# A change to a kernel

A Trainium2 kernel in raw Bass. Each change is traced through the code before it is run; then its result is given, and at the end why.

## The inputs

From the reference program:

~~~python
kernel_name = 'mk_decoder_preln_d1_seqx_r8_6e700e'
~~~

The reference program's inputs, by name, type and shape:

~~~text
x: float32 [2, 512, 128]
ctx_768: float32 [2, 77, 96]
L0_attn_W_qkv: float32 [384, 128]
L0_attn_W_o: float32 [128, 128]
L0_xattn_Wq: float32 [128, 128]
L0_xattn_bq: float32 [128]
L0_xattn_Wk: float32 [96, 128]
L0_xattn_bk: float32 [128]
L0_xattn_Wv: float32 [96, 128]
L0_xattn_bv: float32 [128]
L0_xattn_W1: float32 [128, 256]
L0_xattn_b1: float32 [256]
L0_xattn_W2: float32 [256, 128]
L0_xattn_b2: float32 [128]
L0_ffn_gate_w: float32 [128, 8]
L0_ffn_w1: float32 [8, 128, 512]
L0_ffn_w2: float32 [8, 512, 128]
~~~

## The kernel

This version passes the check below. Parts that the changes do not touch are left out, as marked.

~~~python
from contextlib import ExitStack
import numpy as np
import concourse.bass as bass
from concourse import mybir
F32 = mybir.dt.float32
BF16 = mybir.dt.bfloat16
F32R = mybir.dt.float32r
ALU = mybir.AluOpType
ACT = mybir.ActivationFunctionType
AX = mybir.AxisListType
P = 128
B, S, C, H = 2, 512, 128, 16
HD = C // H
NT = S // P
M, CT = 77, 96
MP = 80
E, CAP, FF = 8, 2 * S // 8, 512
NC = FF // P
G = 4
NG = H // G
SCALE = float(np.float32(HD ** -0.5))
EPS = 1e-5
PARTS = 3
SLOT_ROWS = PARTS * PARTS * HD
ALIBI = SLOT_ROWS
MAXROW = P - 2
VW = 32
def max_units(kind):
    if kind == "cross":
        return [(t, tuple(range(G)), M) for t in range(NT)]
    return ([(3, (h,), 4 * P) for h in range(G)] + [(2, (h,), 3 * P) for h in range(G)]
            + [(1, (0, 1), 2 * P), (1, (2, 3), 2 * P), (0, (0, 1, 2, 3), P)])
def exp_units(kind):
    if kind == "cross":
        return [(S * h, S, [(h, 0, 0, 0)]) for h in range(G)]
    units = []
    for a in (0, 2):
        for h in (a, a + 1):
            units.append((2 * S * h, S, [(h, 0, 0, 0)]))
            units.append((2 * S * h + S, S, [(h, 1, 0, 1), (h, 3, 3 * P, 3)]))
        units.append((2 * S * G + S * (a // 2), S, [(a, 2, 0, 2), (a + 1, 2, 2 * P, 2)]))
    return units
def together(*streams):
    clocks, places, merged = [0.0] * len(streams), [0] * len(streams), []
    while any(p < len(st) for p, st in zip(places, streams)):
        _, i = min((c, i) for i, c in enumerate(clocks) if places[i] < len(streams[i]))
        weight, entry = streams[i][places[i]]
        merged.append((weight, entry))
        clocks[i] += weight
        places[i] += 1
    return merged
def schedule():
    def maxima(n):
        return [(0.6, ("max", n, i)) for i in range(len(max_units(KIND(n))))] + [(1.0, ("negmax", n)), (0, ("negrow", n))]
    def finish(n):
        return [(0.9, ("values", n, j)) for j in range(NT if KIND(n) == "self" else 1)] \
            + [(0.6, ("values_out", n)), (1.2, ("output", n))]
    def step(n, ahead=()):
        entries = []
        add = entries.append
        exp = [("scores", n, i) for i in range(len(exp_units(KIND(n))))]
        mx = [("max", m, i) for m in ahead for i in range(len(max_units(KIND(m))))]
        n_slots = max(len(exp), len(mx))
        chunks = [entry for _, entry in finish(n - 1)] if n not in FIRST else []
        for i in range(n_slots):
            if i < len(exp):
                add((W_SLOT, exp[i]))
            for _ in range(-(-len(mx) // (n_slots - i))):
                add((0 if i < len(exp) else W_SLOT, mx.pop(0)))
                m, last = entries[-1][1][1:]
                if last == len(max_units(KIND(m))) - 1:
                    add((0, ("negmax", m)))
                    pending.append((m, i))
            if pending and (pending[0][1] + 2 == i or pending[0][1] > i >= 1):
                add((0, ("negrow", pending.pop(0)[0])))
            if chunks and i >= (3 if n_slots > 6 else 1):
                add((0, chunks.pop(0)))
        entries.extend((W_SLOT / 2, c) for c in chunks)
        return entries
    pending = []
    W_SLOT = 0.85
    def tail(b):
        return [(1.6, ("onT", b)), (2.4, ("residual", b)), (2.0, ("norm", b)), (1.8, ("xnT", 1, b)), (4, ("q2", b))]
    def mlp(b):
        return [(1.6, ("onT", B + b)), (1.8, ("hidden", b, 0)), (1.8, ("hidden", b, 1)), (3.4, ("mlp", b)),
                (2.0, ("norm", B + b)), (1.8, ("xnT", 2, b)), (2.2, ("gate", b)), (1.2, ("probs", b)),
                (1.5, ("choice", b))]
    def selection(b):
        return [(1.4, ("top", b, r)) for r in range(ROUNDS)] + [(1.6, ("slots", b)), (1, ("slotsT", b))]
    def experts(b):
        first, last = b * E, (b + 1) * E
        entries = [("choose", first), ("gather", first), ("turn", first), ("choose", first + 1)]
        for k in range(first, last):
            entries.append(("experts_hidden", k))
            if k + 1 < last:
                entries.append(("gather", k + 1))
            if k > first:
                entries.append(("combine", k - 1))
            entries.append(("experts_out", k))
            if k + 1 < last:
                entries.append(("turn", k + 1))
            if k + 2 < last:
                entries.append(("choose", k + 2))
        entries += [("combine", last - 1), ("finish", b)]
        return [(W_EXPERT / 6, entry) for entry in entries]
    W_EXPERT = 4.0
    order = maxima(0) + maxima(1)
    order += step(0, [2]) + step(1, [3]) + step(2, [4]) + step(3, [5]) + step(4, [6])
    order += together(step(5, [7]) + step(6) + step(7, [8, 9]), tail(0))
    order += step(8, [10])
    order += together(step(9, [11]) + step(10) + step(11) + finish(11), tail(1))
    order += together(maxima(12) + maxima(13) + step(12, [14]) + step(13, [15]) + step(14) + step(15) + finish(15)
                      + mlp(1), mlp(0) + selection(0))
    order += together(experts(0), selection(1))
    order += experts(1)
    return [entry for _, entry in order]
GROUPS = [("self", b, g) for b in range(B) for g in range(NG)] + [("cross", b, g) for b in range(B) for g in range(NG)]
NGR = len(GROUPS)
ROUNDS = CAP // 8
FIRST = (0, 12)
def KIND(n):
    return GROUPS[n][0]
MX_FIRST, ST_FIRST = [0], [0]
for _kind, _, _ in GROUPS:
    MX_FIRST.append(MX_FIRST[-1] + len(max_units(_kind)))
    ST_FIRST.append(ST_FIRST[-1] + len(exp_units(_kind)))
def play(handlers):
    for what, *args in schedule():
        if what in handlers:
            handlers[what](*args)
def decoder_block(nc, x, first, ctxw, late, rows, k_fixed, q_fixed, k2_fixed, mw1, mw2, out):
    MXB, STB = 3, 3
    ctx = ExitStack()
    with ctx:
        def sb(name, shape, dt=F32):
            return ctx.enter_context(nc.sbuf_tensor(name, shape, dt))
        def sem(name):
            return ctx.enter_context(nc.semaphore(name))
        def cut(tile, *widths):
            at, res = 0, []
            for w in widths:
                res.append(tile[:, at:at + w])
                at += w
            return res
        ps = [ctx.enter_context(nc.psum_tensor(f"bank{i}", [P, 512], F32)) for i in range(8)]
        mx_banks = [ps[2], ps[3], ps[6]]
# ... lines 147 to 158 left out
        wqkvT_sb, ident_sb = cut(first_sb, 3 * C, C)
        ctxw_sb = sb("ctxw_sb", [CT, 2 * C + B * MP])
        wk_sb, wv_sb, ctxT_sb = cut(ctxw_sb, C, C, B * MP)
        late_sb = sb("late_sb", [P, 7 * C + 4 + E])
        woT_sb, wq_sb, w1_sb, w2_sb, iota_sb, b1_sb, bq_sb, bk_sb, gw_sb = cut(late_sb, C, C, 2 * C, 2 * C, C, 2, 1, 1, E)
        rows_sb = sb("rows_sb", [P, 2 * C])
        bv_sb, b2_sb = rows_sb[0:M, 0:C], rows_sb[:, C:2 * C]
        identb = sb("identb", [P, P], BF16)
        maskb = sb("maskb", [P, P], BF16)
        full = [sb(f"full{i}", [P, S]) for i in range(2)]
        rest = [sb(f"rest{i}", [P, S]) for i in range(2)]
        qparts = [sb(f"qparts{i}", [P, PARTS, S], BF16) for i in range(2)]
        kparts = [sb(f"kparts{i}", [P, PARTS, S], BF16) for i in range(2)]
        Qs = [sb(f"Qs{b}", [P, H, S], BF16) for b in range(B)]
        Ks = [sb(f"Ks{b}", [P, H, S], BF16) for b in range(B)]
        K2s = sb("K2s", [P, H, B * MP], BF16)
        Vs = [sb(f"Vs{b}", [P, NT, H, VW]) for b in range(B)]
        V2s = sb("V2s", [M, B, H, VW])
        prob = [sb(f"prob{i}", [P, 5 * 2 * S]) for i in range(2)]
        nmax = [sb(f"nmax{i}", [P, NT, G]) for i in range(2)]
        nmp = [sb(f"nmp{i}", [P, NT, 2, G], BF16) for i in range(2)]
        nmT = [sb(f"nmT{i}", [2 * G, S], BF16) for i in range(2)]
        oT = [sb(f"oT{i}", [P, S]) for i in range(2)]
        rden = sb("rden", [P, NT, G])
        on = [sb(f"on{b}", [P, NT, C]) for b in range(B)]
        onT = sb("onT", [P, S])
        mw1_sb = Ks[0][:].rearrange("p h s -> p (h s)").bitcast(F32).rearrange("p (e f) -> p e f", e=E)
        mw2_sb = Ks[1][:].rearrange("p h s -> p (h s)").bitcast(F32).rearrange("p (e c n) -> p e c n", e=E, c=NC)
        q32 = [Qs[b][:].rearrange("p h s -> p (h s)").bitcast(F32) for b in range(B)]
        h1 = [q32[b][:, 0:2 * S].rearrange("p (j s) -> p j s", j=2) for b in range(B)]
        work, sel, slot = ([q32[b][0:E, i * S:(i + 1) * S] for b in range(B)] for i in (2, 3, 4))
# ... lines 190 to 203 left out
        q_scr = [nc.dram_tensor(f"q_scr{i}", (PARTS, HD * H, S), BF16, kind="Internal").ap() for i in range(2 * B)]
        k_scr = [nc.dram_tensor(f"k_scr{b}", (PARTS, HD * H, S), BF16, kind="Internal").ap() for b in range(B)]
        k2_scr = nc.dram_tensor("k2_scr", (PARTS, HD * H, B * MP), BF16, kind="Internal").ap()
# ... lines 207 to 209 left out
        s_late = sem("s_late")
        s_moew = sem("s_moew")
        s_const = sem("s_const")
        s_fixed = [sem(f"s_fixed{b}") for b in range(B)]
        s_fixed2 = sem("s_fixed2")
        s_vpad = sem("s_vpad")
        s_dve = sem("s_dve")
# ... lines 217 to 220 left out
        s_xn = sem("s_xn")
        s_xnTp = sem("s_xnTp")
        s_xnT = sem("s_xnT")
        s_qp = sem("s_qp")
        s_kp = sem("s_kp")
        s_vp = sem("s_vp")
        s_qfull = sem("s_qfull")
        s_kfull = sem("s_kfull")
        s_qparts = sem("s_qparts")
        s_kparts = sem("s_kparts")
        s_qscr = sem("s_qscr")
        s_kscr = sem("s_kscr")
        s_qstack = [sem(f"s_qstack{i}") for i in range(2 * B)]
        s_kstack = [sem(f"s_kstack{i}") for i in range(B + 1)]
        s_v = sem("s_v")
        s_v2 = sem("s_v2")
        s_mx = sem("s_mx")
        s_mxfree = sem("s_mxfree")
        s_nmp = sem("s_nmp")
        s_nmTp = sem("s_nmTp")
        s_nmT = sem("s_nmT")
        s_nmrow = [sem(f"s_nmrow{i}") for i in range(2)]
        s_st = sem("s_st")
        s_exp = sem("s_exp")
# ... lines 245 to 279 left out
        s_out = sem("s_out")
        q_banks, k_banks, v_banks = (ps[4], ps[7]), (ps[5], ps[0], ps[5]), (ps[6], ps[1], ps[6])
        block = ctx.enter_context(nc.Block())
        @block.sync
        def _(sp):
            def stack_q(i, b):
                sp.wait_ge(s_qparts, i + 1)
                sp.dma_start(q_scr[i].rearrange("p c s -> c p s"), qparts[i % 2][:]).then_inc(s_qscr, 16)
                sp.wait_ge(s_qscr, 16 * (i + 1))
                rows = PARTS * HD
                if i >= B:
                    sp.wait_ge(s_st, ST_FIRST[NG * (b + 1)])
                for p in range(PARTS):
                    src = q_scr[i][p].rearrange("(d h) s -> d (h s)", d=HD).unsqueeze(0).to_broadcast([PARTS, HD, H * S])
                    sp.dma_start(Qs[b][rows * p:rows * p + rows].rearrange("p h s -> p (h s)"), src)\
                        .then_inc(s_qstack[i], 16)
            def stack_k(i, tile, scr, buf, width):
                sp.wait_ge(s_kparts, i + 1)
                sp.dma_start(scr.rearrange("p c s -> c p s"), buf[:, :, 0:width]).then_inc(s_kscr, 16)
                sp.wait_ge(s_kscr, 16 * (i + 1))
                rows = PARTS * HD
                src = scr.rearrange("p (d h) s -> (p d) (h s)", d=HD)
                for r in range(PARTS):
                    sp.dma_start(tile[rows * r:rows * r + rows].rearrange("p h s -> p (h s)"), src)\
                        .then_inc(s_kstack[i], 16)
            xv = x.rearrange("b (t p) c -> p b t c", p=P)
            sp.dma_start(x_sb[:, 0], xv[:, 0]).then_inc(s_x[0], 16)
            sp.dma_start(first_sb[:], first).then_inc(s_first, 16)
            sp.dma_start(x_sb[:, 1], xv[:, 1]).then_inc(s_x[1], 16)
            sp.dma_start(ctxw_sb[:], ctxw).then_inc(s_ctxw, 16)
            sp.dma_start(Ks[0][SLOT_ROWS:P], k_fixed).then_inc(s_fixed[0], 16)
            sp.dma_start(Qs[0][SLOT_ROWS:P], q_fixed).then_inc(s_fixed[0], 16)
            sp.dma_start(late_sb[:], late).then_inc(s_late, 16)
            sp.dma_start(rows_sb[:], rows.partition_broadcast(P)).then_inc(s_late, 16)
            stack_q(0, 0)
            stack_k(0, Ks[0], k_scr[0], kparts[0], S)
            sp.dma_start(Ks[1][SLOT_ROWS:P], k_fixed).then_inc(s_fixed[1], 16)
            sp.dma_start(Qs[1][SLOT_ROWS:P], q_fixed).then_inc(s_fixed[1], 16)
            stack_q(1, 1)
            stack_k(1, Ks[1], k_scr[1], kparts[1], S)
            sp.dma_start(K2s[SLOT_ROWS:P], k2_fixed).then_inc(s_fixed2, 16)
            stack_k(2, K2s, k2_scr, kparts[0], B * MP)
            def negmax(n):
                kind, b, g = GROUPS[n]
                sp.wait_ge(s_nmT, n + 1)
                sp.dma_start(Qs[b][MAXROW:P, G * g:G * g + G], nmT[n % 2][:]).then_inc(s_nmrow[n % 2], 16)
                if n == B * NG:
                    sp.wait_ge(s_st, ST_FIRST[B * NG])
                    sp.dma_start(mw1_sb, mw1).then_inc(s_moew, 16)
                    sp.dma_start(mw2_sb, mw2).then_inc(s_moew, 16)
            def finish(b):
                sp.wait_ge(s_fin, b + 1)
                sp.dma_start(out.rearrange("b (t p) c -> p b t c", p=P)[:, b], x_sb[:, b]).then_inc(s_out, 16)
            play({"negrow": negmax, "q2": lambda b: stack_q(B + b, b), "finish": finish})
            sp.wait_ge(s_out, 16 * B)
        @block.gpsimd
        def _(pool):
            links = 0
            def link(ins):
                nonlocal links
                links += 1
                ins.then_inc(s_pool, 1)
                pool.wait_ge(s_pool, links)
            def rstd_of(n, b):
                pool.wait_ge(s_var, n + 1)
                pool.tensor_tensor(rstd[:, NT * b:NT * b + NT], veps[:, NT * b:NT * b + NT], neghalf[:],
                                   ALU.pow).then_inc(s_rstd, 1)
            def split_keys(i, width):
                pool.wait_ge(s_kfull, i + 1)
                if i >= 2:
                    pool.wait_ge(s_kscr, 16 * (i - 1))
                p, f, r = kparts[i % 2], full[1][:, 0:width], rest[1][:, 0:width]
                link(pool.tensor_copy(p[:, 0, 0:width], f))
                link(pool.tensor_tensor(r, f, p[:, 0, 0:width], ALU.subtract))
                link(pool.tensor_copy(p[:, 1, 0:width], r))
                pool.tensor_tensor(p[:, 2, 0:width], r, p[:, 1, 0:width], ALU.subtract).then_inc(s_kparts, 1)
                pool.wait_ge(s_kparts, i + 1)
            link(pool.memset(neghalf[:], -0.5))
            pool.memset(V2s[:], 0.0).then_inc(s_vpad, 1)
            pool.memset(Vs[0][:], 0.0).then_inc(s_vpad, 1)
            rstd_of(0, 0)
            link(pool.memset(maskb[:], 0.0))
            pool.affine_select(out=maskb[:], in_=maskb[:], compare_op=ALU.is_ge, fill=-1e30, base=0,
                               pattern=[[-1, P]], channel_multiplier=1).then_inc(s_const, 1)
            pool.wait_ge(s_vpad, 2)
            pool.memset(V2s[:, :, :, HD:HD + 1], 1.0).then_inc(s_vpad, 1)
            pool.memset(Vs[0][:, :, :, HD:HD + 1], 1.0).then_inc(s_vpad, 1)
            rstd_of(1, 1)
            split_keys(0, S)
            pool.memset(Vs[1][:], 0.0).then_inc(s_vpad, 1)
            pool.wait_ge(s_vpad, 5)
            pool.memset(Vs[1][:, :, :, HD:HD + 1], 1.0).then_inc(s_vpad, 1)
            split_keys(1, S)
            split_keys(2, B * MP)
            link(pool.memset(ones[:], 1.0))
            def scores(n, i):
                if KIND(n) == "cross":
                    return
                at, width, blocks = exp_units("self")[i]
                pool.wait_ge(s_exp, ST_FIRST[n] + i + 1)
                nb = len(blocks)
                if nb == 1:
                    v = prob[n % 2][:, at:at + P].unsqueeze(1)
                else:
                    step = blocks[1][2]
                    v = prob[n % 2][:, at:at + S].rearrange("p (n s) -> p n s", s=P)[:, 0:step // P + 1:step // P, :]
                pool.affine_select(out=v, in_=v, compare_op=ALU.is_ge, fill=0.0, base=0,
                                   pattern=[[0, nb], [1, P]], channel_multiplier=-1).then_inc(s_causal, 1)
            play({"scores": scores,
                  "norm": lambda i: rstd_of(B + i, i % B)})
        @block.scalar
        def _(act):
            def copy_xnT(i, b, bank):
                act.wait_ge(s_xnTp, i + 1)
                act.copy(xnT[:, b], bank[:]).then_inc(s_xnT, 1)
            def copy_values(b):
                act.wait_ge(s_vp, b + 1)
                act.wait_ge(s_vpad, 4 + 2 * b)
                act.copy(Vs[b][:, :, :, 0:HD], v_banks[b][:].rearrange("p (t h d) -> p t h d", t=NT, d=HD))\
                    .then_inc(s_v, 1)
            def copy_keys(i, width):
                act.wait_ge(s_kp, i + 1)
                if i >= 1:
                    act.wait_ge(s_kparts, i)
                if i < B:
                    act.copy(full[1][:, 0:width], k_banks[i][:, 0:width]).then_inc(s_kfull, 1)
                else:
                    act.activation(full[1][:, 0:width], k_banks[i][:, 0:width], ACT.Identity, bias=bk_sb[:, 0:1])\
                        .then_inc(s_kfull, 1)
            for b in range(B):
                copy_xnT(b, b, ps[2 + b])
                copy_keys(b, S)
                copy_values(b)
            act.wait_ge(s_vp, 3)
            for b in range(B):
                act.copy(V2s[:, b, :, 0:HD], v_banks[2][0:M, b * C:(b + 1) * C].rearrange("p (h d) -> p h d", d=HD))\
                    .then_inc(s_v, 1)
            act.wait_ge(s_late, 32)
            copy_keys(2, B * MP)
            def negmax_out(n):
                act.wait_ge(s_nmTp, n + 1)
                if n >= 2:
                    act.wait_ge(s_nmrow[n % 2], 16 * (n // 2))
                act.copy(nmT[n % 2][:], tp_bank[:].bitcast(BF16)[0:2 * G, 0:S]).then_inc(s_nmT, 1)
            def scores(n, i):
                rows = P if KIND(n) == "self" else M
                at, width, blocks = exp_units(KIND(n))[i]
                seq = ST_FIRST[n] + i
                act.wait_ge(s_st, seq + 1)
                if n >= 2:
                    act.wait_ge(s_pv, n - 1)
                act.activation(prob[n % 2][0:rows, at:at + width], st_banks[seq % STB][0:rows, 0:width],
                               ACT.Exp).then_inc(s_exp, 1)
            def values_out(n):
                act.wait_ge(s_pv, n + 1)
                if n >= 2:
                    act.wait_ge(s_oTp, n - 1)
                act.copy(oT[n % 2][:], pv_bank[:]).then_inc(s_oT, 1)
            def hidden_mlp(b, j):
                act.wait_ge(s_h1p, 2 * b + j + 1)
                act.activation(h1[b][:, j], tp_bank[:], ACT.Relu, bias=b1_sb[:, j:j + 1]).then_inc(s_h1, 1)
            def gate(b):
                act.wait_ge(s_gz, b + 1)
                act.activation(pr[b][:], pr[b][:], ACT.Exp).then_inc(s_gexp, 1)
            def turn(k):
                act.wait_ge(s_turn, k + 1)
                if k >= 2:
                    act.wait_ge(s_comb, k - 1)
                act.copy(scatter[k % 2][:], turn_bank[:].rearrange("p (t s) -> p t s", t=NT)).then_inc(s_scatter, 1)
            def experts_hidden(k):
                act.wait_ge(s_hid, k + 1)
                if k >= 2:
                    act.wait_ge(s_yp, k - 1)
                act.activation(hidden[k % 2], hid_banks[k % 2][:], ACT.Gelu).then_inc(s_gelu, 1)
            def experts_out(k):
                act.wait_ge(s_yp, k + 1)
                act.wait_ge(s_pslot, k + 1)
                if k >= 2:
                    act.wait_ge(s_comb, k - 1)
                act.activation(ys[k % 2][:, 0], y_bank[:, 0:C], ACT.Copy, scale=pslot[k % 2][:, 0:1])\
                    .then_inc(s_yhi, 1)
            play({"negrow": negmax_out, "scores": scores, "values_out": values_out,
                  "xnT": lambda ln, b: copy_xnT(B * ln + b, b, tp_bank), "hidden": hidden_mlp, "gate": gate,
                  "turn": turn, "experts_hidden": experts_hidden, "experts_out": experts_out})
        @block.vector
        def _(dve):
            links = 0
            def link(ins):
                nonlocal links
                links += 1
                ins.then_inc(s_dve, 1)
                dve.wait_ge(s_dve, links)
            def statistics(b):
                for t in range(NT):
                    ins = dve.bn_stats(stats[:, t], x_sb[:, b, t])
                link(ins)
                for t in range(NT):
                    ins = dve.bn_aggr(mv[:, NT * b + t], stats[:, t])
                link(ins)
                dve.tensor_scalar(veps[:, NT * b:NT * b + NT], mv[:, NT * b:NT * b + NT, 1], EPS, None, ALU.add)\
                    .then_inc(s_var, 1)
            def normalise_tokens(n, b):
                dve.wait_ge(s_rstd, n + 1)
                for t in range(NT):
                    i = NT * b + t
                    ins = dve.tensor_scalar(xn[:, b, t], x_sb[:, b, t], mv[:, i, 0:1], rstd[:, i:i + 1],
                                            ALU.subtract, ALU.mult)
                ins.then_inc(s_xn, 1)
                dve.wait_ge(s_xn, n + 1)
            def split_queries(i, bank, bias):
                dve.wait_ge(s_qp, i + 1)
                p, f, r = qparts[i % 2], full[0][:], rest[0][:]
                if i >= 2:
                    dve.wait_ge(s_qscr, 16 * (i - 1))
                dve.tensor_scalar(f, bank[:], bias, SCALE, ALU.add, ALU.mult).then_inc(s_qfull, 1)
                dve.wait_ge(s_qfull, i + 1)
                link(dve.tensor_copy(p[:, 0], f))
                link(dve.tensor_tensor(r, f, p[:, 0], ALU.subtract))
                link(dve.tensor_copy(p[:, 1], r))
                dve.tensor_tensor(p[:, 2], r, p[:, 1], ALU.subtract).then_inc(s_qparts, 1)
            dve.wait_ge(s_x[0], 16)
            statistics(0)
            normalise_tokens(0, 0)
            dve.wait_ge(s_first, 16)
            dve.tensor_copy(identb[:], ident_sb).then_inc(s_identb, 1)
            dve.wait_ge(s_x[1], 16)
            statistics(1)
            normalise_tokens(1, 1)
            for b in range(B):
                split_queries(b, q_banks[b], 0.0)
            dve.wait_ge(s_v, 2 * B)
            dve.wait_ge(s_late, 32)
            for b in range(B):
                v = V2s[:, b, :, 0:HD]
                dve.tensor_tensor(v, v, bv_sb.rearrange("p (h d) -> p h d", d=HD), ALU.add).then_inc(s_v2, 1)
            def maxima(n, i):
                t, heads, keys = max_units(KIND(n))[i]
                seq = MX_FIRST[n] + i
                dve.wait_ge(s_mx, seq + 1)
                bank = mx_banks[seq % MXB][:, 0:len(heads) * keys].rearrange("p (h k) -> p h k", k=keys)
                dve.tensor_reduce(nmax[n % 2][:, t, heads[0]:heads[0] + len(heads)], bank, AX.X, ALU.max,
                                  negate=True).then_inc(s_mxfree, 1)
            def negmax(n):
                dve.wait_ge(s_mxfree, MX_FIRST[n + 1])
                if n >= 2:
                    dve.wait_ge(s_nmTp, n - 1)
                link(dve.tensor_copy(nmp[n % 2][:, :, 0, :], nmax[n % 2][:]))
                dve.tensor_tensor(nmp[n % 2][:, :, 1, :], nmax[n % 2][:], nmp[n % 2][:, :, 0, :], ALU.subtract)\
                    .then_inc(s_nmp, 1)
            def output(n):
                kind, b, g = GROUPS[n]
                dve.wait_ge(s_oTp, n + 1)
                tp = tp_bank[:].rearrange("p (t h w) -> p t h w", t=NT, w=VW)
                link(dve.reciprocal(rden[:], tp[:, :, :, HD]))
                w = G * HD
                o = on[b][:, :, w * g:w * g + w].rearrange("p t (h d) -> p t h d", d=HD)
                dve.tensor_tensor(o, tp[:, :, :, 0:HD], rden[:].unsqueeze(3).to_broadcast([P, NT, G, HD]),
                                  ALU.mult).then_inc(s_on, 1)
                dve.wait_ge(s_on, n + 1)
            def copy_onT(i):
                dve.wait_ge(s_onTp, i + 1)
                dve.tensor_copy(onT[:], tp_bank[:]).then_inc(s_onT, 1)
            def add_residual(i, b):
                dve.wait_ge(s_resp, i + 1)
                xb = x_sb[:, b].rearrange("p t c -> p (t c)")
                dve.tensor_tensor(xb, tp_bank[:], xb, ALU.add).then_inc(s_res, 1)
                dve.wait_ge(s_res, i + 1)
                if i >= B:
                    link(dve.tensor_tensor(x_sb[:, b], x_sb[:, b], b2_sb.unsqueeze(1).to_broadcast([P, NT, C]),
                                           ALU.add))
                statistics(b)
            def split_tokens(ln, b):
                if ln < 2:
                    return
                link(dve.tensor_copy(xns[b][:, 0], xn[:, b]))
                dve.tensor_tensor(xns[b][:, 1], xn[:, b], xns[b][:, 0], ALU.subtract).then_inc(s_xns, 1)
            def gate(b):
                dve.wait_ge(s_gate, b + 1)
                z = tp_bank[:, 0:NT * E].rearrange("p (n e) -> p n e", e=E)
                link(dve.tensor_reduce(gmax[:], z, AX.X, ALU.max))
                dve.tensor_tensor(pr[b][:], z, gmax[:].unsqueeze(2).to_broadcast([P, NT, E]), ALU.subtract)\
                    .then_inc(s_gz, 1)
            def probs(b):
                dve.wait_ge(s_gexp, b + 1)
                link(dve.tensor_reduce(gsum[:], pr[b][:], AX.X, ALU.add))
                link(dve.reciprocal(gsum[:], gsum[:]))
                dve.tensor_tensor(pr[b][:], pr[b][:], gsum[:].unsqueeze(2).to_broadcast([P, NT, E]), ALU.mult)\
                    .then_inc(s_pr, 1)
                dve.wait_ge(s_pr, b + 1)
            def choice(b):
                link(dve.tensor_copy(prs[b][:, :, :, 0], pr[b][:]))
                dve.tensor_tensor(prs[b][:, :, :, 1], pr[b][:], prs[b][:, :, :, 0], ALU.subtract).then_inc(s_prs, 1)
                dve.wait_ge(s_prT, b + 1)
                dve.tensor_copy(work[b], tp_bank[0:E, :]).then_inc(s_work, 1)
                dve.wait_ge(s_work, b + 1)
            def top(b, r):
                link(dve.max(top8[:], work[b]))
                link(dve.match_replace(work[b], top8[:], work[b], -1.0))
            def slots(b):
                link(dve.tensor_scalar(sel[b], work[b], 0.0, None, ALU.is_lt))
                link(dve.tensor_tensor_scan(slot[b], sel[b], ones[:], 0.0, ALU.add, ALU.mult))
                dve.tensor_tensor(slot[b], slot[b], sel[b], ALU.mult).then_inc(s_slot, 1)
            def slotsT(b):
                dve.wait_ge(s_slotT, b + 1)
                dve.tensor_copy(slT[b][:], tp_bank[:, 0:NT * E].rearrange("p (t n) -> p t n", t=NT)).then_inc(s_slT, 1)
                dve.wait_ge(s_slT, b + 1)
            def choose(k):
                b, e = divmod(k, E)
                if k >= 2:
                    dve.wait_ge(s_turn, k - 1)
                dve.tensor_tensor(onehot[k % 2][:], iota_sb.unsqueeze(1).to_broadcast([P, NT, CAP]),
                                  slT[b][:, :, e:e + 1].to_broadcast([P, NT, CAP]), ALU.is_equal)\
                    .then_inc(s_onehot, 1)
            def gather(k):
                dve.wait_ge(s_gather, k + 1)
                if k >= 2:
                    dve.wait_ge(s_hid, k - 1)
                bank = gather_banks[k % 2]
                dve.tensor_copy(xin[k % 2], bank[:, 0:CAP]).then_inc(s_xin, 1)
                if k >= 2:
                    dve.wait_ge(s_y, k - 1)
                dve.tensor_reduce(pslot[k % 2][:], bank[:, CAP:CAP + 2], AX.X, ALU.add).then_inc(s_pslot, 1)
            def experts_out(k):
                dve.wait_ge(s_yhi, k + 1)
                dve.wait_ge(s_pslot, k + 1)
                dve.scalar_tensor_tensor(ys[k % 2][:, 1], y_bank[:, 0:C], pslot[k % 2][:, 0:1], ys[k % 2][:, 0],
                                         ALU.mult, ALU.subtract).then_inc(s_y, 1)
            def finish(b):
                dve.wait_ge(s_comb, E * (b + 1))
                xb = x_sb[:, b].rearrange("p t c -> p (t c)")
                dve.tensor_tensor(xb, comb_bank[:], xb, ALU.add).then_inc(s_fin, 1)
# ... lines 611 to 617 left out
        def _(pe):
            def transposed(bank, tiles):
                for t in range(NT):
                    src = tiles(t)
                    ins = pe.transpose(bank[0:src.shape[1], t * P:t * P + P], src, ident_sb)
                return ins
            pe.wait_ge(s_first, 16)
            for b in range(B):
                pe.wait_ge(s_xn, b + 1)
                transposed(ps[2 + b], lambda t: xn[:, b, t]).then_inc(s_xnTp, 1)
                pe.wait_ge(s_xnT, b + 1)
                pe.matmul(k_banks[b][:], wqkvT_sb[:, C:2 * C], xnT[:, b], start=True, stop=True).then_inc(s_kp, 1)
                pe.matmul(q_banks[b][:], wqkvT_sb[:, 0:C], xnT[:, b], start=True, stop=True).then_inc(s_qp, 1)
                for t in range(NT):
# ... lines 632 to 636 left out
            for b in range(B):
                ins = pe.matmul(v_banks[2][0:M, b * C:(b + 1) * C], ctxT_sb[:, MP * b:MP * b + M], wv_sb, start=True,
                                stop=True)
            ins.then_inc(s_vp, 1)
            pe.wait_ge(s_kfull, 1)
            pe.matmul(k_banks[2][:, 0:B * MP], wk_sb, ctxT_sb, start=True, stop=True).then_inc(s_kp, 1)
            pe.wait_ge(s_const, 1)
            pe.wait_ge(s_identb, 1)
            pe.wait_ge(s_xnT, B)
            pe.wait_ge(s_v, 2 * B)
            pe.wait_ge(s_kfull, 3)
            pe.wait_ge(s_qfull, B)
            def operands(n):
                kind, b, g = GROUPS[n]
                if kind == "self":
                    return Qs[b][:, G * g:G * g + G], Ks[b][:, G * g:G * g + G]
                return Qs[b][:, G * g:G * g + G], K2s[:, G * g:G * g + G, MP * b:MP * b + M]
            def max_scores(n, i):
                kind, b, g = GROUPS[n]
                q, k = operands(n)
                t, heads, keys = max_units(kind)[i]
                seq = MX_FIRST[n] + i
                if i == 0:
                    if kind == "self":
                        pe.wait_ge(s_qstack[b], 16 * PARTS)
                        pe.wait_ge(s_kstack[b], 16 * PARTS)
                        pe.wait_ge(s_fixed[b], 32)
                    else:
                        pe.wait_ge(s_qstack[B + b], 16 * PARTS)
                        pe.wait_ge(s_kstack[B], 16 * PARTS)
                        pe.wait_ge(s_fixed2, 16)
                if seq >= MXB:
                    pe.wait_ge(s_mxfree, seq - MXB + 1)
                bank = mx_banks[seq % MXB]
                for j, h in enumerate(heads):
                    ins = pe.matmul(bank[:, j * keys:(j + 1) * keys], q[0:MAXROW, h, t * P:(t + 1) * P],
                                    k[0:MAXROW, h, 0:keys], start=(j == 0), stop=(kind == "cross"),
                                    skip_group_check=True)
                    if kind == "self":
                        ins = pe.matmul(bank[:, (j + 1) * keys - P:(j + 1) * keys], identb[:], maskb[:],
                                        start=False, stop=True, skip_group_check=True)
                ins.then_inc(s_mx, 1)
            def negmax(n):
                pe.wait_ge(s_nmp, n + 1)
                take_tp((s_nmT, n + 1))
                for t in range(NT):
                    ins = pe.transpose(tp_bank[:].bitcast(BF16)[0:2 * G, t * P:(t + 1) * P],
                                       nmp[n % 2][:, t].rearrange("p i h -> p (i h)"), identb[:])
                ins.then_inc(s_nmTp, 1)
            def scores(n, i):
                kind, b, g = GROUPS[n]
                q, k = operands(n)
                at, width, blocks = exp_units(kind)[i]
                seq = ST_FIRST[n] + i
                if i == 0:
                    pe.wait_ge(s_nmrow[n % 2], 16 * (n // 2 + 1))
                if seq >= STB:
                    pe.wait_ge(s_exp, seq - STB + 1)
                for m, (h, j, col, qt) in enumerate(blocks):
                    rows, keys = (P, k[:, h, j * P:(j + 1) * P]) if kind == "self" else (M, k[:, h, :])
                    ins = pe.matmul(st_banks[seq % STB][0:rows, col:col + S - qt * P], keys, q[:, h, qt * P:S],
                                    start=(m == 0), stop=True, skip_group_check=True)
                ins.then_inc(s_st, 1)
# ... lines 700 to 719 left out
            def take_tp(user):
                nonlocal tp_user
                if tp_user:
                    pe.wait_ge(*tp_user)
                tp_user = user
            def output(n):
                pe.wait_ge(s_oT, n + 1)
                take_tp((s_on, n + 1))
                transposed(tp_bank, lambda t: oT[n % 2][:, t * P:(t + 1) * P]).then_inc(s_oTp, 1)
            def turn_on(i):
                pe.wait_ge(s_on, NG * (i + 1))
                take_tp((s_onT, i + 1))
                transposed(tp_bank, lambda t: on[i % B][:, t]).then_inc(s_onTp, 1)
            def residual(b):
                pe.wait_ge(s_late, 32)
                pe.wait_ge(s_onT, b + 1)
                take_tp((s_res, b + 1))
                for t in range(NT):
                    ins = pe.matmul(tp_bank[:, t * C:(t + 1) * C], onT[:, t * P:(t + 1) * P], woT_sb, start=True,
                                    stop=True)
                ins.then_inc(s_resp, 1)
            def turn_xn(ln, b):
                i = B * ln + b
                pe.wait_ge(s_xn, i + 1)
                take_tp((s_xnT, i + 1))
                transposed(tp_bank, lambda t: xn[:, b, t]).then_inc(s_xnTp, 1)
            def q2(b):
                pe.wait_ge(s_xnT, B + b + 1)
                take_tp((s_qfull, B + b + 1))
                pe.matmul(tp_bank[:], wq_sb, xnT[:, b], start=True, stop=True).then_inc(s_qp, 1)
            def hidden_mlp(b, j):
                pe.wait_ge(s_onT, B + b + 1)
                take_tp((s_h1, 2 * b + j + 1))
                pe.matmul(tp_bank[:], w1_sb[:, j * C:(j + 1) * C], onT[:], start=True, stop=True).then_inc(s_h1p, 1)
            def mlp(b):
                pe.wait_ge(s_h1, 2 * b + 2)
                take_tp((s_res, B + b + 1))
                for t in range(NT):
                    for j in range(2):
                        ins = pe.matmul(tp_bank[:, t * C:(t + 1) * C], h1[b][:, j, t * P:(t + 1) * P],
                                        w2_sb[:, j * C:(j + 1) * C], start=(j == 0), stop=(j == 1),
                                        skip_group_check=True)
                ins.then_inc(s_resp, 1)
            def gate(b):
                pe.wait_ge(s_xnT, 2 * B + b + 1)
                take_tp((s_gz, b + 1))
                for t in range(NT):
                    ins = pe.matmul(tp_bank[:, t * E:(t + 1) * E], xnT[:, b, t * P:(t + 1) * P], gw_sb, start=True,
                                    stop=True)
                ins.then_inc(s_gate, 1)
            def choice(b):
                pe.wait_ge(s_pr, b + 1)
                take_tp((s_work, b + 1))
                transposed(tp_bank, lambda t: pr[b][:, t]).then_inc(s_prT, 1)
            def slots(b):
                pe.wait_ge(s_slot, b + 1)
                take_tp((s_slT, b + 1))
                for t in range(NT):
                    ins = pe.transpose(tp_bank[:, t * E:(t + 1) * E], slot[b][:, t * P:(t + 1) * P],
                                       ident_sb[0:E, 0:E])
                ins.then_inc(s_slotT, 1)
# ... lines 781 to 794 left out
                                    stop=(t == NT - 1), skip_group_check=True)
                ins.then_inc(s_gather, 1)
            def turn(k):
                if k >= 1:
                    pe.wait_ge(s_scatter, k)
                transposed(turn_bank, lambda t: onehot[k % 2][:, t].bitcast(F32)).then_inc(s_turn, 1)
            def experts_hidden(k):
                b, e = divmod(k, E)
                if k == 0:
                    pe.wait_ge(s_moew, 32)
                pe.wait_ge(s_xin, k + 1)
                if k >= 2:
                    pe.wait_ge(s_gelu, k - 1)
                for c in range(NC):
                    ins = pe.matmul(hid_banks[k % 2][:, c * CAP:(c + 1) * CAP], mw1_sb[:, e, c * P:(c + 1) * P],
                                    xin[k % 2], start=(c == 0), stop=True, skip_group_check=True)
                ins.then_inc(s_hid, 1)
            def experts_out(k):
                b, e = divmod(k, E)
                pe.wait_ge(s_gelu, k + 1)
                if k >= 1:
                    pe.wait_ge(s_y, k)
                for c in range(NC):
                    ins = pe.matmul(y_bank[:, 0:C], hidden[k % 2][:, c * CAP:(c + 1) * CAP], mw2_sb[:, e, c],
                                    start=(c == 0), stop=(c == NC - 1))
                ins.then_inc(s_yp, 1)
            def combine(k):
# ... lines 822 to 831 left out
                ins.then_inc(s_comb, 1)
            play({"max": max_scores, "negrow": negmax, "scores": scores, "values": values, "output": output,
                  "onT": turn_on, "residual": residual, "xnT": turn_xn, "q2": q2, "hidden": hidden_mlp, "mlp": mlp,
                  "gate": gate, "choice": choice, "slotsT": slots, "gather": gather, "turn": turn, "experts_hidden": experts_hidden,
                  "experts_out": experts_out, "combine": combine})
def bf16_parts(v):
    out = []
    for _ in range(PARTS):
        hi = (v.view(np.uint32) & np.uint32(0xFFFF0000)).view(np.float32)
        out.append((hi.view(np.uint32) >> 16).astype(np.uint16))
        v = (v - hi).astype(np.float32)
    return np.stack(out)
def fixed_rows(rows, width):
    out = np.zeros((P - SLOT_ROWS, H, width), np.uint16)
    for row, bits in rows:
        out[row - SLOT_ROWS] = bits
    return out
def shape_constants():
    slopes = np.float32([(2.0 ** -0.5) ** (i + 1) for i in range(H)])
    alibi = bf16_parts(np.ascontiguousarray(-(slopes[:, None] * np.arange(S, dtype=np.float32)[None, :])))
    one = np.uint16(0x3F80)
    return {
        "k_fixed": fixed_rows([(ALIBI + i, alibi[i]) for i in range(PARTS)] + [(MAXROW, one), (MAXROW + 1, one)], S),
        "q_fixed": fixed_rows([(ALIBI + i, one) for i in range(PARTS)], S),
        "k2_fixed": fixed_rows([(MAXROW, one), (MAXROW + 1, one)], B * MP),
    }
def kernel(x, ctx_768, L0_attn_W_qkv, L0_attn_W_o, L0_xattn_Wq, L0_xattn_bq, L0_xattn_Wk, L0_xattn_bk,
# ... lines 859 to 861 left out
    from concourse.bass_utils import run_bass_kernel_spmd
    a = np.asarray
    def channel_first(w):
        return w.reshape(w.shape[0], H, HD).transpose(0, 2, 1).reshape(w.shape[0], C)
    wqkvT = a(L0_attn_W_qkv).T
    padded = np.zeros((CT, B, MP), np.float32)
    padded[:, :, 0:M] = a(ctx_768).transpose(2, 0, 1)
    iota = np.broadcast_to(np.arange(1, P + 1, dtype=np.float32), (P, P))
    data = {
        "x": a(x),
        "first": np.concatenate([channel_first(wqkvT[:, 0:C]), channel_first(wqkvT[:, C:2 * C]),
                                 wqkvT[:, 2 * C:], np.eye(P, dtype=np.float32)], axis=1),
        "ctxw": np.concatenate([channel_first(a(L0_xattn_Wk)), a(L0_xattn_Wv), padded.reshape(CT, B * MP)], axis=1),
        "late": np.concatenate([
# ... lines 876 to 886 left out
    for name, v in data.items():
        v = np.ascontiguousarray(v)
        arrays[f"in_{name}"] = v
        t = nc.dram_tensor(f"in_{name}", v.shape, mybir.dt.from_np(v.dtype), kind="ExternalInput").ap()
        args[name] = t.bitcast(BF16) if v.dtype == np.uint16 else t
    out = nc.dram_tensor("out", (B, S, C), F32, kind="ExternalOutput").ap()
# ... lines 893 to 896 left out
~~~

## The check

Each version is built for the chip and then run in the instruction-level simulator with its race detector on. The run must end, and the outputs must be finite and agree with the reference within bounds. A version can fail by a data race, a semaphore race, a deadlock, NaN or inf, wrong values, a read of memory that it has not written, or a refusal by the build. The simulator fills memory that was never written with NaN and refuses most reads of bytes that still belong to an earlier tile.

## Change 1, to the kernel above

~~~diff
--- before.py
+++ after.py
@@ -23,7 +23,8 @@
 PARTS = 3
 SLOT_ROWS = PARTS * PARTS * HD
 ALIBI = SLOT_ROWS
-MAXROW = P - 2
+MAXROW = 96
+ROWS = MAXROW + 2
 VW = 32
 def max_units(kind):
     if kind == "cross":
@@ -104,13 +105,13 @@
         entries += [("combine", last - 1), ("finish", b)]
         return [(W_EXPERT / 6, entry) for entry in entries]
     W_EXPERT = 4.0
-    order = maxima(0) + maxima(1)
+    order = maxima(0) + maxima(1) + [(0, ("context_keys",))]
     order += step(0, [2]) + step(1, [3]) + step(2, [4]) + step(3, [5]) + step(4, [6])
     order += together(step(5, [7]) + step(6) + step(7, [8, 9]), tail(0))
     order += step(8, [10])
     order += together(step(9, [11]) + step(10) + step(11) + finish(11), tail(1))
     order += together(maxima(12) + maxima(13) + step(12, [14]) + step(13, [15]) + step(14) + step(15) + finish(15)
-                      + mlp(1), mlp(0) + selection(0))
+                      + mlp(1), mlp(0) + selection(0), [(5, ("weights", i)) for i in range(4)])
     order += together(experts(0), selection(1))
     order += experts(1)
     return [entry for _, entry in order]
@@ -128,6 +129,11 @@
     for what, *args in schedule():
         if what in handlers:
             handlers[what](*args)
+def split(engine, link, parts, value, rest):
+    link(engine.tensor_copy(parts[:, 0], value))
+    link(engine.tensor_tensor(rest, value, parts[:, 0], ALU.subtract))
+    link(engine.tensor_copy(parts[:, 1], rest))
+    return engine.tensor_tensor(parts[:, 2], rest, parts[:, 1], ALU.subtract)
 def decoder_block(nc, x, first, ctxw, late, rows, k_fixed, q_fixed, k2_fixed, mw1, mw2, out):
     MXB, STB = 3, 3
     ctx = ExitStack()
@@ -165,8 +171,8 @@
         bv_sb, b2_sb = rows_sb[0:M, 0:C], rows_sb[:, C:2 * C]
         identb = sb("identb", [P, P], BF16)
         maskb = sb("maskb", [P, P], BF16)
-        full = [sb(f"full{i}", [P, S]) for i in range(2)]
-        rest = [sb(f"rest{i}", [P, S]) for i in range(2)]
+        full = [sb(f"full{i}", [P, S]) for i in range(3)]
+        rest = [sb(f"rest{i}", [P, S]) for i in range(3)]
         qparts = [sb(f"qparts{i}", [P, PARTS, S], BF16) for i in range(2)]
         kparts = [sb(f"kparts{i}", [P, PARTS, S], BF16) for i in range(2)]
         Qs = [sb(f"Qs{b}", [P, H, S], BF16) for b in range(B)]
@@ -307,30 +313,34 @@
             sp.dma_start(first_sb[:], first).then_inc(s_first, 16)
             sp.dma_start(x_sb[:, 1], xv[:, 1]).then_inc(s_x[1], 16)
             sp.dma_start(ctxw_sb[:], ctxw).then_inc(s_ctxw, 16)
-            sp.dma_start(Ks[0][SLOT_ROWS:P], k_fixed).then_inc(s_fixed[0], 16)
-            sp.dma_start(Qs[0][SLOT_ROWS:P], q_fixed).then_inc(s_fixed[0], 16)
+            sp.dma_start(Ks[0][SLOT_ROWS:ROWS], k_fixed).then_inc(s_fixed[0], 16)
+            sp.dma_start(Qs[0][SLOT_ROWS:ROWS], q_fixed).then_inc(s_fixed[0], 16)
             sp.dma_start(late_sb[:], late).then_inc(s_late, 16)
             sp.dma_start(rows_sb[:], rows.partition_broadcast(P)).then_inc(s_late, 16)
+            stack_k(0, Ks[0], k_scr[0], kparts[0], S)
             stack_q(0, 0)
-            stack_k(0, Ks[0], k_scr[0], kparts[0], S)
-            sp.dma_start(Ks[1][SLOT_ROWS:P], k_fixed).then_inc(s_fixed[1], 16)
-            sp.dma_start(Qs[1][SLOT_ROWS:P], q_fixed).then_inc(s_fixed[1], 16)
+            sp.dma_start(Ks[1][SLOT_ROWS:ROWS], k_fixed).then_inc(s_fixed[1], 16)
+            sp.dma_start(Qs[1][SLOT_ROWS:ROWS], q_fixed).then_inc(s_fixed[1], 16)
             stack_q(1, 1)
             stack_k(1, Ks[1], k_scr[1], kparts[1], S)
-            sp.dma_start(K2s[SLOT_ROWS:P], k2_fixed).then_inc(s_fixed2, 16)
-            stack_k(2, K2s, k2_scr, kparts[0], B * MP)
             def negmax(n):
                 kind, b, g = GROUPS[n]
                 sp.wait_ge(s_nmT, n + 1)
-                sp.dma_start(Qs[b][MAXROW:P, G * g:G * g + G], nmT[n % 2][:]).then_inc(s_nmrow[n % 2], 16)
-                if n == B * NG:
+                sp.dma_start(Qs[b][MAXROW:ROWS, G * g:G * g + G], nmT[n % 2][:]).then_inc(s_nmrow[n % 2], 16)
+            def context_keys():
+                sp.dma_start(K2s[SLOT_ROWS:ROWS], k2_fixed).then_inc(s_fixed2, 16)
+                stack_k(2, K2s, k2_scr, kparts[0], B * MP)
+            def weights(i):
+                if i == 0:
                     sp.wait_ge(s_st, ST_FIRST[B * NG])
-                    sp.dma_start(mw1_sb, mw1).then_inc(s_moew, 16)
-                    sp.dma_start(mw2_sb, mw2).then_inc(s_moew, 16)
+                tile, src = ((mw1_sb, mw1), (mw2_sb, mw2))[i // 2]
+                half = slice(i % 2 * (E // 2), (i % 2 + 1) * (E // 2))
+                sp.dma_start(tile[:, half], src[:, half]).then_inc(s_moew, 16)
             def finish(b):
                 sp.wait_ge(s_fin, b + 1)
                 sp.dma_start(out.rearrange("b (t p) c -> p b t c", p=P)[:, b], x_sb[:, b]).then_inc(s_out, 16)
-            play({"negrow": negmax, "q2": lambda b: stack_q(B + b, b), "finish": finish})
+            play({"negrow": negmax, "q2": lambda b: stack_q(B + b, b), "finish": finish,
+                  "context_keys": context_keys, "weights": weights})
             sp.wait_ge(s_out, 16 * B)
         @block.gpsimd
         def _(pool):
@@ -344,16 +354,6 @@
                 pool.wait_ge(s_var, n + 1)
                 pool.tensor_tensor(rstd[:, NT * b:NT * b + NT], veps[:, NT * b:NT * b + NT], neghalf[:],
                                    ALU.pow).then_inc(s_rstd, 1)
-            def split_keys(i, width):
-                pool.wait_ge(s_kfull, i + 1)
-                if i >= 2:
-                    pool.wait_ge(s_kscr, 16 * (i - 1))
-                p, f, r = kparts[i % 2], full[1][:, 0:width], rest[1][:, 0:width]
-                link(pool.tensor_copy(p[:, 0, 0:width], f))
-                link(pool.tensor_tensor(r, f, p[:, 0, 0:width], ALU.subtract))
-                link(pool.tensor_copy(p[:, 1, 0:width], r))
-                pool.tensor_tensor(p[:, 2, 0:width], r, p[:, 1, 0:width], ALU.subtract).then_inc(s_kparts, 1)
-                pool.wait_ge(s_kparts, i + 1)
             link(pool.memset(neghalf[:], -0.5))
             pool.memset(V2s[:], 0.0).then_inc(s_vpad, 1)
             pool.memset(Vs[0][:], 0.0).then_inc(s_vpad, 1)
@@ -365,12 +365,16 @@
             pool.memset(V2s[:, :, :, HD:HD + 1], 1.0).then_inc(s_vpad, 1)
             pool.memset(Vs[0][:, :, :, HD:HD + 1], 1.0).then_inc(s_vpad, 1)
             rstd_of(1, 1)
-            split_keys(0, S)
             pool.memset(Vs[1][:], 0.0).then_inc(s_vpad, 1)
             pool.wait_ge(s_vpad, 5)
             pool.memset(Vs[1][:, :, :, HD:HD + 1], 1.0).then_inc(s_vpad, 1)
-            split_keys(1, S)
-            split_keys(2, B * MP)
+            for i, width in ((1, S), (2, B * MP)):
+                pool.wait_ge(s_kfull, i + 1)
+                if i == 2:
+                    pool.wait_ge(s_kscr, 16)
+                split(pool, link, kparts[i % 2][:, :, 0:width], full[2][:, 0:width], rest[2][:, 0:width])\
+                    .then_inc(s_kparts, 1)
+                pool.wait_ge(s_kparts, i + 1)
             link(pool.memset(ones[:], 1.0))
             def scores(n, i):
                 if KIND(n) == "cross":
@@ -399,12 +403,12 @@
                     .then_inc(s_v, 1)
             def copy_keys(i, width):
                 act.wait_ge(s_kp, i + 1)
-                if i >= 1:
+                if i == 2:
                     act.wait_ge(s_kparts, i)
                 if i < B:
-                    act.copy(full[1][:, 0:width], k_banks[i][:, 0:width]).then_inc(s_kfull, 1)
+                    act.copy(full[1 + i][:, 0:width], k_banks[i][:, 0:width]).then_inc(s_kfull, 1)
                 else:
-                    act.activation(full[1][:, 0:width], k_banks[i][:, 0:width], ACT.Identity, bias=bk_sb[:, 0:1])\
+                    act.activation(full[2][:, 0:width], k_banks[i][:, 0:width], ACT.Identity, bias=bk_sb[:, 0:1])\
                         .then_inc(s_kfull, 1)
             for b in range(B):
                 copy_xnT(b, b, ps[2 + b])
@@ -488,15 +492,12 @@
                 dve.wait_ge(s_xn, n + 1)
             def split_queries(i, bank, bias):
                 dve.wait_ge(s_qp, i + 1)
-                p, f, r = qparts[i % 2], full[0][:], rest[0][:]
+                f = full[0][:]
                 if i >= 2:
                     dve.wait_ge(s_qscr, 16 * (i - 1))
                 dve.tensor_scalar(f, bank[:], bias, SCALE, ALU.add, ALU.mult).then_inc(s_qfull, 1)
                 dve.wait_ge(s_qfull, i + 1)
-                link(dve.tensor_copy(p[:, 0], f))
-                link(dve.tensor_tensor(r, f, p[:, 0], ALU.subtract))
-                link(dve.tensor_copy(p[:, 1], r))
-                dve.tensor_tensor(p[:, 2], r, p[:, 1], ALU.subtract).then_inc(s_qparts, 1)
+                split(dve, link, qparts[i % 2], f, rest[0][:]).then_inc(s_qparts, 1)
             dve.wait_ge(s_x[0], 16)
             statistics(0)
             normalise_tokens(0, 0)
@@ -505,6 +506,8 @@
             dve.wait_ge(s_x[1], 16)
             statistics(1)
             normalise_tokens(1, 1)
+            dve.wait_ge(s_kfull, 1)
+            split(dve, link, kparts[0], full[1][:], rest[1][:]).then_inc(s_kparts, 1)
             for b in range(B):
                 split_queries(b, q_banks[b], 0.0)
             dve.wait_ge(s_v, 2 * B)
@@ -649,8 +652,8 @@
             def operands(n):
                 kind, b, g = GROUPS[n]
                 if kind == "self":
-                    return Qs[b][:, G * g:G * g + G], Ks[b][:, G * g:G * g + G]
-                return Qs[b][:, G * g:G * g + G], K2s[:, G * g:G * g + G, MP * b:MP * b + M]
+                    return Qs[b][0:ROWS, G * g:G * g + G], Ks[b][0:ROWS, G * g:G * g + G]
+                return Qs[b][0:ROWS, G * g:G * g + G], K2s[0:ROWS, G * g:G * g + G, MP * b:MP * b + M]
             def max_scores(n, i):
                 kind, b, g = GROUPS[n]
                 q, k = operands(n)
@@ -801,7 +804,7 @@
             def experts_hidden(k):
                 b, e = divmod(k, E)
                 if k == 0:
-                    pe.wait_ge(s_moew, 32)
+                    pe.wait_ge(s_moew, 64)
                 pe.wait_ge(s_xin, k + 1)
                 if k >= 2:
                     pe.wait_ge(s_gelu, k - 1)
@@ -842,7 +845,7 @@
         v = (v - hi).astype(np.float32)
     return np.stack(out)
 def fixed_rows(rows, width):
-    out = np.zeros((P - SLOT_ROWS, H, width), np.uint16)
+    out = np.zeros((ROWS - SLOT_ROWS, H, width), np.uint16)
     for row, bits in rows:
         out[row - SLOT_ROWS] = bits
     return out
~~~

### Trace

1. The diff, in order:
- `MAXROW` goes from 126 to 96 and `ROWS` = 98 is new. This touches `Qs`, `Ks`, `K2s` and the fixed inputs.
- The schedule gains `("context_keys",)` after `maxima(1)`, and four `("weights", i)` entries of weight 5 in the last attention segment.
- A `split` helper is added. `full` and `rest` grow to three tiles each.
- On sync, the fixed DMAs stop at `ROWS`, `stack_k(0)` precedes `stack_q(0)`, the `K2s` work moves into `context_keys`, and the expert weights become four half DMAs on `s_moew`.
- On gpsimd, `split_keys` goes. Only keys 1 and 2 are split there, through `full[2]`/`rest[2]`.
- On scalar, `copy_keys` waits for `s_kparts` only at `i == 2` and writes `full[1 + i]` or `full[2]`.
- On vector, `split_queries` uses the helper, and key set 0 is split there, incrementing `s_kparts`.
- On tensor, the operands are cut to `0:ROWS` and the `s_moew` wait is 64.
- `fixed_rows` returns 26 rows.

2. Row layout. HD = 8, so SLOT_ROWS = 72 and the fixed rows are 72..97, matching `ROWS - SLOT_ROWS` = 26. Rows 72..74 hold ALiBi, 75..95 are zeros from `np.zeros`, and 96 and 97 hold ones on the key side. The maxima contract `q[0:MAXROW]`, rows 0..95, and omit the maximum rows as before. Scores contract 98 rows. Are all 98 written? The stacks write 3 × 24 = 72 rows and the fixed DMA writes 26. `max_scores` waits for both at `i == 0`. Rows 98..127 are never read as Q or K, because `operands` cuts them off. Closed.

3. Negative-max row. `nmT` is [8, 512] and the destination `Qs[b][MAXROW:ROWS, 4g:4g+4]` is 2 × 4 × 512, the same element order as before. The fixed DMA's zeros land earlier, since PE waits `s_fixed[b]` at 32 before the maxima that feed `nmT`. The `s_nmrow` counts do not change.

4. Does the move of `context_keys` create a cycle? Sync now runs `negmax(0)` and `negmax(1)` first, waiting for `s_nmT` 1 and 2. PE reaches those transposes after `s_kfull` 3. That needs ACT's `copy_keys(2)`, which needs `s_kparts` 2, from the splits of keys 0 and 1. Pool's split of keys 2 needs `s_kscr` 16, from `stack_k(0)` at the start of sync's preamble. None of these needs `context_keys`. The first reader of `K2s` is the maxima of group 8, scheduled in step 6, and it waits `s_kstack[B]` 48 and `s_fixed2` 16. No cycle.

5. Weights. `together` emits `weights(0)` near the segment start and the others at clocks 5, 10 and 15. The first waits `s_st` for `ST_FIRST[8]`, so all self scores have completed. PE matmuls complete in order, so the self maxima issued before them have also finished reading `Ks`. The other three follow that wait on sync. Four DMAs give 64, the new threshold. Halves 0:4 and 4:8 cover E = 8. The source layouts lie in the left-out part of `kernel`, which is not guessed at.

6. Buffers. `full[1]` is written by `copy_keys(0)` and read only by DVE after `s_kfull` 1. `full[2]` is written by `copy_keys(1)`, read by Pool after `s_kfull` 2, and rewritten by `copy_keys(2)` after `s_kparts` 2. A total of 2 can exist only when both key-set-0 and key-set-1 splits have incremented, because Pool's third increment needs its own wait for 2 first. That reuse holds. Pool's rewrite of `kparts[0]` for keys 2 waits `s_kscr` 16, the end of sync's read. The two new tiles add 4 KiB per partition; the full total cannot be formed from the printed lines.

7. Who can meet each wait on `s_kparts`? Formerly Pool made all three increments in program order. Now DVE makes the one for keys 0, and Pool those for keys 1 and 2. Sync's first wait is `sp.wait_ge(s_kparts, i + 1)` with i = 0, threshold 1. Could Pool's increment for keys 1 arrive first?
- Pool's path: ACT `copy_keys(1)` raises `s_kfull` to 2, then Pool runs four operations and increments.
- DVE's path: after `normalise_tokens(1, 1)`, it waits `s_kfull` 1, then runs four operations and increments.
- ACT's `copy_keys(1)` depends on `s_kp` 2, thus on PE's batch-1 work and `s_xn` 2. That is DVE's normalisation, which comes before the DVE split, not after it.

8. Is there an indirect edge from the DVE split to Pool's increment? The removed `if i >= 1: act.wait_ge(s_kparts, i)` supplied one: `copy_keys(1)` waited for 1. With `if i == 2` it is gone. Up to its keys-1 increment, Pool waits on `s_pool`, `s_var`, `s_vpad` and `s_kfull`, at counts none of which needs the DVE split. PE's printed batch-1 lines wait for `s_xn` and `s_xnT`; ACT waits for `s_xnTp`, `s_kp`, `s_vp` and `s_vpad`. Lines 632 to 636 are left out, so no edge can be read from them. Pool's only wait on the sum, `pool.wait_ge(s_kparts, i + 1)` at i = 1, comes after its own increment.

9. Following that through: if DVE is late, Pool's keys-1 increment makes `s_kparts` 1. Sync then starts the DMA from `kparts[0]` while DVE is still writing it. The Trainium skill's overview says engines run in parallel and synchronise only through semaphores. Even when DVE is first, as the probable timing has it, the threshold-1 wait can be met by either of two unordered increments. Program order on one queue no longer identifies the producer.

10. Remaining places. `split(dve, link, kparts[0], ...)` uses legal SBUF operands, and its intermediate links use `s_dve` on DVE. The second split uses `s_pool` on Pool. `stack_k(1)` waits for 2, which requires both contributions, so it alone is sound. `s_kscr` increments are all from sync and each is awaited. The 98-row matmuls start at partition 0.

11. Weighing: layout, reuse, the schedule and the weight counts close. The open fault is `s_kparts`, whose threshold of 1 can be met by DVE's key-0 or Pool's key-1 increment after the ordering wait was removed. That ambiguity exists on every schedule. The data overlap on `kparts[0]` follows only under the late-DVE timing, so a semaphore race is the forecast first failure. The remaining doubt is whether the detector reports it when DVE arrives first.

Verdict before the run: it fails with a semaphore race (chance of passing: 14 in 100).

### Result

The version failed with a semaphore race.

~~~text
SemaphoreRace: Pool (I-177) increments semaphore 125:s_kparts from 1 to 2 and is not ordered after SP (I-61)'s wait for it >= 1, which can be met by DVE (I-1011) (incremented it to 1) and also by this update: on hardware the wait may pass after either.
~~~

## Trying a fix

Steps 7 and 8 found it: SP's wait for `s_kparts` >= 1 can be met by DVE's keys-0 increment or Pool's unordered keys-1 increment, here from 1 to 2. Pool must wait for DVE's increment first; that spares ACT the wait which the change removed.

~~~diff
--- before.py
+++ after.py
@@ -371,4 +371,5 @@
             for i, width in ((1, S), (2, B * MP)):
                 pool.wait_ge(s_kfull, i + 1)
+                pool.wait_ge(s_kparts, i)
                 if i == 2:
                     pool.wait_ge(s_kscr, 16)
~~~

Pool's keys-1 increment now follows its own wait for 1, which only DVE can meet, so it is ordered after the increment that SP counts. At i = 2 the wait repeats one already passed. DVE's split needs `s_kfull` 1 and Pool's earlier `s_rstd` increments, nothing later from Pool, so no cycle appears. What remains is a hidden second fault, perhaps in the weight halves or the new row layout; the printed lines show none. Chance of passing: 88 in 100.

The patched version passed the check.

The run confirms that the patch cures the fault: Pool's keys-1 increment now follows the one that SP counts. The patched version was not run on a chip. It gives up the overlap of Pool's keys-1 split with DVE's keys-0 split. The wait stands before all four operations, though only the last one increments. ACT's `copy_keys(1)` stays free, and no printed line needs the same mend.

## Why change 1 failed

An increment that a wait for at least a count did not count, but by which that wait can also be met, must be ordered after that wait, or after the increments that the wait counted. Pool's keys-1 increment had neither order. In the first kernel Pool alone made all the increments, in program order.

On a chip the data could be wrong: a Pool increment that came first would let SP copy `kparts[0]` while DVE still writes it. That order is not run, and the dependency chain makes it improbable.

The trace in hindsight. The forecast before the first run was right. Steps 7 and 8 decided it.

Step 4 is false in "scheduled in step 6": group 8's maxima come from `step(7, [8, 9])`, though its waits close the point all the same. Step 8 is false in "Pool's only wait on the sum": Pool also waits at i = 2, for 3; this leaves the finding intact.

Step 6 miscounts in "Pool's third increment": the increment for keys 2 is the third on `s_kparts` but only Pool's second, and the reuse argument holds all the same. Read as the only sound wait, step 10's "it alone is sound" is too narrow: `stack_k(2)` waits for 3, which needs all three increments. Step 8 could not read the left-out PE lines; the message agrees with there being no ordering edge in them. The result also settles step 11's doubt: the detector reports the pair even with DVE first. The pass of the patched version supports the closures of layout, reuse, `context_keys` and the 64 count in this check.

To carry over. When one of several increments of a shared counting semaphore moves to another engine, check for each threshold that only the intended increments can reach it, and look for removed waits that used to order the producers.
